# A change to a kernel

A Trainium2 kernel in Tile for eight cores. Each change is traced through the code before it is run; then its result is given, and at the end why.

## The inputs

From the reference program:

~~~python
kernel_name = 'mk_xattn_ffn_d1_seqx_r4_bb3742'
~~~

The reference program's inputs, by name, type and shape, before any split over the cores:

~~~text
x: bfloat16 [4, 512, 512]
ctx_512: bfloat16 [4, 512, 128]
L0_xattn_W0: bfloat16 [8, 128, 64]
L0_xattn_a_self0: bfloat16 [8, 64]
L0_xattn_a_neigh0: bfloat16 [8, 64]
L0_xattn_b0: bfloat16 [8, 64]
L0_xattn_W1: bfloat16 [8, 512, 64]
L0_xattn_a_self1: bfloat16 [8, 64]
L0_xattn_a_neigh1: bfloat16 [8, 64]
L0_xattn_b1: bfloat16 [8, 64]
L0_ffn_gate_w: bfloat16 [16, 512]
L0_ffn_expert_up_w: bfloat16 [16, 704, 512]
L0_ffn_expert_down_w: bfloat16 [16, 512, 352]
L0_ffn_shared_up_w: bfloat16 [1408, 512]
L0_ffn_shared_down_w: bfloat16 [512, 704]
~~~

## The kernel

This version passes the check below. Parts that the changes do not touch are left out, as marked.

~~~python
import concourse.bass as bass
import concourse.tile as tile
from concourse import mybir
from concourse.masks import make_identity
from contextlib import ExitStack
from concourse.libnrt import PhysicalAddress, get_dma_mask_from_physical, logical_to_physical_core_id
F32 = mybir.dt.float32
BF = mybir.dt.bfloat16
I32 = mybir.dt.int32
U32 = mybir.dt.uint32
ACT = mybir.ActivationFunctionType
ALU = mybir.AluOpType
AX = mybir.AxisListType
GROUPS = [4, 4, 4, 2, 1, 1]
def input_shard_spec():
    return {
        "x": (("core_a", "core_b"), None, None),
        "ctx_512": (("core_a", "core_b"), None, None),
    }
def kernel(tc, ins, outs):
    nc = tc.nc
    x = ins["x"]
    ctx = ins["ctx_512"]
    out = outs[0]
    V = nc.vector
    S = nc.scalar
    T = nc.tensor
    with ExitStack() as es:
# ... lines 29 to 32 left out
        acc = [psA.tile([128, 512], F32, name=f"acc{t}") for t in range(2)]
        U = [psA.tile([128, 2, 256], F32, name=f"U{c}") for c in range(3)]
        M = [psA.tile([128, 512], F32, name=f"M{k}") for k in range(3)]
        gbanks = [u[:].rearrange("p a b -> p (a b)") for u in U] + [m[:] for m in M]
        gcount = [0]
        def gbank():
            gcount[0] += 1
            return gbanks[(gcount[0] - 1) % 6]
        ges = ExitStack()
        gpool = ges.enter_context(tc.sbuf_pool(name="gat", bufs=1))
        tpool = ges.enter_context(tc.sbuf_pool(name="tmp", bufs=2))
        xt = gpool.tile([128, 4, 512], BF, name="xt")
        for t in range(4):
            nc.scalar.dma_start(out=xt[:, t, :], in_=x[0, t * 128:(t + 1) * 128, :])
        ctxn = gpool.tile([128, 4, 128], BF, name="ctxn")
        nc.sync.dma_start(out=ctxn[:], in_=ctx[0].rearrange("(c p) f -> p c f", p=128))
        w0 = gpool.tile([128, 8, 64], BF, name="w0")
        nc.sync.dma_start(out=w0[:], in_=ins["L0_xattn_W0"].rearrange("h f o -> f h o"))
        bb = gpool.tile([1, 2, 512], BF, name="bb")
        nc.sync.dma_start(out=bb[:, 0], in_=ins["L0_xattn_b0"].rearrange("h o -> (h o)").unsqueeze(0))
        nc.sync.dma_start(out=bb[:, 1], in_=ins["L0_xattn_b1"].rearrange("h o -> (h o)").unsqueeze(0))
        gwn = gpool.tile([16, 512], BF, name="gwn")
        nc.sync.dma_start(out=gwn[:], in_=ins["L0_ffn_gate_w"][:, :])
        w1 = gpool.tile([128, 8, 4, 64], BF, name="w1")
        nc.sync.dma_start(out=w1[:], in_=ins["L0_xattn_W1"].rearrange("h (p c) o -> p h c o", c=4))
        av = gpool.tile([8, 2, 2, 64], BF, name="av")
        for l in range(2):
            for k, nm in enumerate(("self", "neigh")):
                nc.scalar.dma_start(out=av[:, l, k, :], in_=ins[f"L0_xattn_a_{nm}{l}"][:, :])
        pid = nc.sync.partition_id()
        offs = (pid % 2) * 256
        xo = ppool.tile([128, 2, 512], BF, name="xo")
        nc.sync.dma_start(out=xo[:], in_=x[0, bass.ds(offs, 256), :].rearrange("(t p) d -> p t d", p=128))
        offpe = (nc.tensor.partition_id() % 2) * 256
        su = wpool.tile([128, 4, 1408], BF, name="su")
        sd = wpool.tile([128, 6, 512], BF, name="sd")
        nc.sync.dma_start_transpose(out=su[:], in_=ins["L0_ffn_shared_up_w"][:, :])
        for i in range(2):
            nc.sync.dma_start_transpose(out=sd[:, 3 * i:3 * i + 2, :], in_=ins["L0_ffn_shared_down_w"][:, 352 * i:352 * i + 256])
            nc.sync.dma_start_transpose(out=sd[:, 3 * i + 2:3 * i + 3, :], in_=ins["L0_ffn_shared_down_w"][:, 352 * i + 224:352 * i + 352])
        eus, eds, where = [], [], []
        uw, dw = ins["L0_ffn_expert_up_w"], ins["L0_ffn_expert_down_w"]
        def load_group(pool, gi):
            e0 = sum(GROUPS[:gi])
            k = GROUPS[gi]
            eu = pool.tile([128, 4, k * 704], BF, name=f"eu{gi}")
            ed = pool.tile([128, 3, k * 512], BF, name=f"ed{gi}")
            nc.sync.dma_start_transpose(out=eu[:], in_=uw[e0:e0 + k].rearrange("e h d -> (e h) d"))
            dv = dw[e0:e0 + k].rearrange("e d h -> (e d) h")
            nc.sync.dma_start_transpose(out=ed[:, 0:2, :], in_=dv[:, 0:256])
            nc.sync.dma_start_transpose(out=ed[:, 2:3, :], in_=dv[:, 224:352])
            eus.append(eu)
            eds.append(ed)
            where.extend((gi, j) for j in range(k))
        for gi in range(2):
            load_group(wpool, gi)
        zz = cpool.tile([128, 512], BF, name="zz")
        nc.gpsimd.memset(zz[:], 0.0)
        ident = cpool.tile([128, 128], BF, name="ident")
        make_identity(nc, ident[:])
        ones = cpool.tile([128, 128], BF, name="ones")
        nc.gpsimd.memset(ones[:], 1.0)
        onesf = cpool.tile([1, 128], F32, name="onesf")
        nc.gpsimd.memset(onesf[:], 1.0)
        identf = cpool.tile([128, 128], F32, name="identf")
        nc.gpsimd.tensor_copy(identf[:], ident[:])
        triu = cpool.tile([128, 128], BF, name="triu")
        nc.gpsimd.affine_select(out=triu[:], in_=ones[:], pattern=[[1, 128]], compare_op=ALU.is_gt,
                                fill=0.0, base=0, channel_multiplier=-1)
        iota1 = cpool.tile([128, 256], BF, name="iota1")
        nc.gpsimd.iota(iota1[:], [[1, 256]], base=1, channel_multiplier=0, allow_small_or_imprecise_dtypes=True)
        iota16 = cpool.tile([128, 16], F32, name="iota16")
        nc.gpsimd.iota(iota16[:], [[1, 16]], base=0, channel_multiplier=0, allow_small_or_imprecise_dtypes=True)
        m32 = cpool.tile([128, 1], F32, name="m32")
        nc.gpsimd.memset(m32[:], 1.0)
        nc.gpsimd.memset(m32[0:32], 0.0)
        low = cpool.tile([128, 4, 4], F32, name="low")
# ... lines 110 to 112 left out
        y = ppool.tile([128, 2, 512], F32, name="y")
        xn = ppool.tile([128, 2, 512], BF, name="xn")
        xnT = ppool.tile([128, 4, 256], BF, name="xnT")
        posm = ppool.tile([128, 2, 16], F32, name="posm")
        cw = ppool.tile([128, 2, 16], F32, name="cw")
        ci = ppool.tile([1, 2, 16], I32, name="ci")
        sgu = [ppool.tile([128, 3, 2, 256], BF, name=f"sgu{k}") for k in range(2)]
        xgs = [ppool.tile([128, 4, 256], BF, name=f"xg{k}") for k in range(2)]
        Ps = [ppool.tile([128, 2, 256], BF, name=f"P{k}") for k in range(2)]
        yys = [ppool.tile([128, 2, 512], BF, name=f"yy{k}") for k in range(2)]
# ... lines 123 to 127 left out
        oh = gpool.tile([128, 4, 512], BF, name="oh")
        ohT = gpool.tile([128, 4, 512], BF, name="ohT")
        zT = gpool.tile([128, 512], BF, name="zT")
        h = gpool.tile([128, 4, 4, 128], BF, name="h")
        gT = gpool.tile([128, 4, 256], BF, name="gT")
        gw = gpool.tile([128, 4, 16], F32, name="gw")
        gwb = gpool.tile([128, 4, 16], BF, name="gwb")
        csb = gpool.tile([128, 16], F32, name="csb")
        junk = gpool.tile([128, 512], BF, name="junk")
        xm4 = gpool.tile([128, 4], F32, name="xm4")
        xs2 = gpool.tile([128, 4], F32, name="xs2")
        ssq = gpool.tile([128, 2, 4], F32, name="ssq")
        viol = gpool.tile([128, 2], F32, name="viol")
        flag = gpool.tile([1, 1], I32, name="flag")
        def warm(n):
            for _ in range(n):
                T.matmul(acc[1][:], lhsT=zz[:, 0:128], rhs=zz[:], start=True, stop=True)
        def elu_act(ps):
            r = tpool.tile([128, 512], F32, name="elu_r")
            S.activation(out=r[:], in_=ps, func=ACT.Relu, scale=-1.0)
            S.activation(out=r[:], in_=r[:], func=ACT.Exp, scale=-1.0)
            return r
        ms_ = tc.manual_schedule(engines={mybir.EngineType.PE, mybir.EngineType.Activation, mybir.EngineType.DVE, mybir.EngineType.Pool})
        es.enter_context(ms_)
        dgs, zps, hps, rel = {}, {}, {}, {}
        def stA(t):
            mx = tpool.tile([128, 8], F32, name="mx")
            V.max(out=mx[:], in_=xt[:, t, :])
            nc.gpsimd.tensor_copy(xm4[:, t:t + 1], mx[:, 0:1])
            cnt = tpool.tile([128, 1], F32, name="cnt")
            V.tensor_scalar(out=oh[:, t, :], in0=xt[:, t, :], scalar1=mx[:, 0:1], scalar2=0.0,
                            op0=ALU.is_equal, op1=ALU.add, accum_out=cnt[:])
            rc = tpool.tile([128, 1], F32, name="rc")
            V.reciprocal(rc[:], cnt[:])
            dg = tpool.tile([128, 128], BF, name="dg")
            V.tensor_scalar(out=dg[:], in0=ident[:], scalar1=rc[:], scalar2=None, op0=ALU.mult)
            dgs[t] = dg
        def stB(t):
            b = gbank()
            for c in range(4):
                T.matmul(b[:, c * 128:(c + 1) * 128], lhsT=oh[:, t, c * 128:(c + 1) * 128], rhs=dgs[t][:], start=True, stop=True)
            S.copy(ohT[:, :, t * 128:(t + 1) * 128], b.rearrange("p (a b) -> p a b", a=4))
        def stC(t):
            b = gbank()
            for c in range(4):
                T.matmul(b[:, 0:128], lhsT=ctxn[:, c, :], rhs=ohT[:, c, t * 128:(t + 1) * 128], start=(c == 0), stop=(c == 3))
            V.tensor_copy(zT[:, t * 128:(t + 1) * 128], b[:, 0:128])
        def stD(t):
            b = gbank()
            T.matmul(b, lhsT=ones[0:1, :], rhs=bb[:, 0], start=True, stop=False)
            T.matmul(b, lhsT=zT[:, t * 128:(t + 1) * 128], rhs=w0[:].rearrange("p h o -> p (h o)"), start=False, stop=True)
            rel[t] = (elu_act(b), b)
        def stE(t):
            r, b = rel[t]
            V.scalar_tensor_tensor(out=h[:, t].rearrange("q c p -> q p c"), in0=r[:].rearrange("q (p c) -> q p c", c=4),
                                   scalar=-1.0, in1=b.rearrange("q (p c) -> q p c", c=4), op0=ALU.add, op1=ALU.max)
        for t in range(4):
            S.activation(out=junk[:], in_=xt[:, t, :], func=ACT.Square, accum_out=xs2[:, t:t + 1])
        warm(14)
        stA(0)
        stB(0)
        stA(1)
        warm(1)
        stC(0)
        stB(1)
        stD(0)
        stA(2)
        stC(1)
        stB(2)
        stD(1)
        stE(0)
        stA(3)
        stC(2)
        stB(3)
        stD(2)
        stE(1)
        stC(3)
        b = gbank()
        for c in range(4):
            T.matmul(b[:, c * 16:(c + 1) * 16], lhsT=gwn[:, c * 128:(c + 1) * 128], rhs=ident[:16, :16], start=True, stop=True)
        stD(3)
        stE(2)
        S.copy(gw[:].rearrange("p a b -> p (a b)"), b[:, 0:64])
        S.copy(gwb[:].rearrange("p a b -> p (a b)"), b[:, 0:64])
        wsq = gpool.tile([128, 8, 4, 64], BF, name="wsq")
        w0sq = gpool.tile([128, 512], BF, name="w0sq")
        asq = gpool.tile([8, 2, 128], F32, name="asq")
        an2 = gpool.tile([8, 2], F32, name="an2")
        wn2 = gpool.tile([1, 2, 8], F32, name="wn2")
        kk = gpool.tile([1, 2], F32, name="kk")
        kb = gpool.tile([128, 2], F32, name="kb")
        S.activation(out=wsq[:].rearrange("p h c o -> p (h c o)"), in_=w1[:].rearrange("p h c o -> p (h c o)"), func=ACT.Square)
        S.activation(out=w0sq[:], in_=w0[:].rearrange("p h o -> p (h o)"), func=ACT.Square)
        S.activation(out=asq[:].rearrange("p l f -> p (l f)"), in_=av[:].rearrange("p l k o -> p (l k o)"), func=ACT.Square)
        for c in range(4):
            S.activation(out=junk[:, 0:128], in_=ctxn[:, c, :], func=ACT.Square, accum_out=ssq[:, 0, c:c + 1])
        bw = [gbank(), gbank()]
        def norms():
            T.matmul(bw[0][0:1, :], lhsT=ones[:, 0:1], rhs=w0sq[:], start=True, stop=True)
            for c in range(4):
                T.matmul(bw[1][0:1, :].rearrange("p (h o) -> p h o", o=64), lhsT=ones[:, 0:1], rhs=wsq[:, :, c, :], start=(c == 0), stop=(c == 3))
            for l in range(2):
                V.tensor_reduce(out=wn2[:, l], in_=bw[l][0:1, :].rearrange("p (h o) -> p h o", o=64), axis=AX.X, op=ALU.add)
            V.tensor_reduce(out=an2[:], in_=asq[:], axis=AX.X, op=ALU.add)
        def check1():
            b = gbank()
            for l in range(2):
                T.matmul(b[0:1, 8 * l:8 * l + 8], lhsT=an2[:, l:l + 1], rhs=identf[0:8, 0:8], start=True, stop=True)
            V.tensor_tensor(out=wn2[:].rearrange("p l h -> p (l h)"), in0=wn2[:].rearrange("p l h -> p (l h)"), in1=b[0:1, 0:16], op=ALU.mult)
            V.tensor_reduce(out=kk[:], in_=wn2[:], axis=AX.X, op=ALU.max)
            return b
        def check1b(b):
            T.matmul(b[:, 16:18], lhsT=onesf[:], rhs=kk[:], start=True, stop=True)
            V.tensor_copy(kb[:], b[:, 16:18])
        def check2():
            bnd = tpool.tile([128, 2, 4], F32, name="bnd")
            V.tensor_tensor(out=bnd[:], in0=ssq[:], in1=kb[:].unsqueeze(2).to_broadcast([128, 2, 4]), op=ALU.mult)
            yield
            V.tensor_tensor(out=cl[:], in0=cl[:], in1=cr[:], op=ALU.is_lt)
            yield
            V.tensor_reduce(out=viol[:, 1:2], in_=bnd[:].rearrange("p l t -> p (l t)"), axis=AX.X, op=ALU.max)
            yield
            V.tensor_reduce(out=viol[:, 0:1], in_=cl[:].rearrange("p k t -> p (k t)"), axis=AX.X, op=ALU.add)
            yield
            V.tensor_scalar(out=viol[:, 1:2], in0=viol[:, 1:2], scalar1=117000.0, scalar2=viol[:, 0:1], op0=ALU.is_gt, op1=ALU.add)
            b = gbank()
            T.matmul(b[0:1, 32:33], lhsT=viol[:, 1:2], rhs=onesc[:], start=True, stop=True)
            yield
            yield
            yield
            V.tensor_scalar(out=flag[:], in0=b[0:1, 32:33], scalar1=0.0, scalar2=None, op0=ALU.add)
        onesc = gpool.tile([128, 1], F32, name="onesc")
        G = nc.gpsimd
        G.memset(onesc[:], 1.0)
        p1 = gpool.tile([128, 4], F32, name="p1")
        p2 = gpool.tile([128, 4], F32, name="p2")
        cl = gpool.tile([128, 2, 4], F32, name="cl")
        cr = gpool.tile([128, 2, 4], F32, name="cr")
        half_ = gpool.tile([128, 4, 256], F32, name="half_")
# ... lines 267 to 272 left out
        G.tensor_scalar(out=p1[:], in0=xs1, scalar1=1.0 / 512, scalar2=None, op0=ALU.mult)
        G.tensor_tensor(out=p2[:], in0=xm4[:], in1=p1[:], op=ALU.subtract)
        G.tensor_tensor(out=p1[:], in0=p1[:], in1=p1[:], op=ALU.mult)
        G.tensor_scalar(out=xs2[:], in0=xs2[:], scalar1=1.0001 / 512, scalar2=None, op0=ALU.mult)
        G.tensor_tensor(out=p1[:], in0=xs2[:], in1=p1[:], op=ALU.subtract)
        G.tensor_scalar(out=cr[:, 0], in0=p1[:], scalar1=3.7, scalar2=3.7e-5, op0=ALU.mult, op1=ALU.add)
        G.tensor_tensor(out=cl[:, 0], in0=p2[:], in1=p2[:], op=ALU.mult)
        G.tensor_tensor(out=cl[:, 1], in0=xm4[:], in1=xm4[:], op=ALU.mult)
        G.tensor_scalar(out=cr[:, 1], in0=cl[:, 0], scalar1=2.0 ** -14, scalar2=None, op0=ALU.mult)
        gp = [gbank(), gbank()]
        for c in range(4):
            if c == 3:
                stE(3)
            for f in range(4):
                T.matmul(gp[f // 2][:, (f % 2) * 256:(f % 2 + 1) * 256], lhsT=h[:, c, f, :], rhs=ohT[:, c, bass.ds(offpe, 256)],
                         start=(c == 0 and f % 2 == 0), stop=(c == 3), skip_group_check=True)
        for f in range(2):
            (S.copy if f else V.tensor_copy)(gT[:, 2 * f:2 * f + 2, :].rearrange("p a b -> p (a b)"), gp[f])
        b = gbank()
        for c in range(4):
            T.matmul(b[:, 0:16], lhsT=ones[:], rhs=gwb[:, c, :], start=(c == 0), stop=(c == 3))
        S.copy(csb[:], b[:, 0:16])
        for c in range(4):
            S.activation(out=junk[:].rearrange("q (c p) -> q c p", c=4), in_=h[:, c], func=ACT.Square, accum_out=ssq[:, 1, c:c + 1])
        norms()
        bk = check1()
        ops_ = [gbank(), gbank()]
        for t in range(2):
            T.matmul(ops_[t], lhsT=ones[0:1, :], rhs=bb[:, 1], start=True, stop=False)
        mv = tpool.tile([128, 2, 2], F32, name="mv")
        ve = tpool.tile([128, 2], F32, name="ve")
        rs = tpool.tile([128, 2], F32, name="rs")
        sh = tpool.tile([128, 2], I32, name="sh")
        q = tpool.tile([128, 2], F32, name="q")
        u = tpool.tile([128, 2, 2], F32, name="u")
        nmean = tpool.tile([128, 2], F32, name="nmean")
        nb = tpool.tile([128, 2], F32, name="nb")
        v = tpool.tile([128, 2, 16], F32, name="v")
        rb = gbank()
        raws = [rb[:, 0:16], rb[:, 16:32]]
        yTs = []
        def l1a(t):
            for f in range(4):
                T.matmul(ops_[t].rearrange("q (h o) -> q h o", o=64), lhsT=gT[:, f, t * 128:(t + 1) * 128], rhs=w1[:, :, f, :], start=False, stop=(f == 3))
            r = elu_act(ops_[t])
            e1 = tpool.tile([128, 512], F32, name="e1")
            V.scalar_tensor_tensor(out=e1[:], in0=r[:], scalar=-1.0, in1=ops_[t], op0=ALU.add, op1=ALU.max)
            V.tensor_tensor(out=y[:, t, :], in0=e1[:], in1=xo[:, t, :], op=ALU.add)
            st = tpool.tile([128, 6], F32, name="st")
            V.bn_stats(out=st[:], in_=y[:, t, :])
            V.bn_aggr(out=mv[:, t], in_=st[:])
        def l1b(t):
            yp = gbank()
            for c in range(4):
                T.transpose(yp[:, c * 128:(c + 1) * 128], y[:, t, c * 128:(c + 1) * 128], identf[:])
            yT = tpool.tile([128, 4, 128], F32, name="yT")
            S.copy(yT[:].rearrange("p a b -> p (a b)"), yp)
            yTs.append(yT)
        def l1c(t):
            raw = raws[t]
            for c in range(4):
                T.matmul(raw, lhsT=yTs[t][:, c, :], rhs=gw[:, c, :], start=(c == 0), stop=(c == 3))
        l1a(0)
        check1b(bk)
        l1a(1)
        warm(2)
        l1b(0)
        warm(6)
        l1b(1)
        l1c(0)
        warm(3)
        l1c(1)
        def newton(fill):
            V.tensor_scalar(out=nmean[:], in0=mv[:, :, 0], scalar1=-1.0, scalar2=None, op0=ALU.mult)
            next(fill, None)
            V.tensor_scalar(out=ve[:], in0=mv[:, :, 1], scalar1=1e-5, scalar2=None, op0=ALU.add)
            next(fill, None)
            V.tensor_scalar(out=sh[:], in0=ve[:].bitcast(I32), scalar1=1, scalar2=None, op0=ALU.logical_shift_right)
            next(fill, None)
            V.tensor_scalar(out=rs[:].bitcast(I32), in0=sh[:], scalar1=-1.0, scalar2=float(0x5f3759df), op0=ALU.mult, op1=ALU.add)
            next(fill, None)
            V.tensor_tensor(out=q[:], in0=rs[:], in1=rs[:], op=ALU.mult)
            next(fill, None)
            V.tensor_tensor(out=q[:], in0=q[:], in1=ve[:], op=ALU.mult)
            next(fill, None)
            V.scalar_tensor_tensor(out=u[:, :, 0], in0=q[:], scalar=3.0, in1=rs[:], op0=ALU.subtract, op1=ALU.mult)
            next(fill, None)
            V.tensor_tensor(out=q[:], in0=u[:, :, 0], in1=u[:, :, 0], op=ALU.mult)
            next(fill, None)
            V.tensor_tensor(out=q[:], in0=q[:], in1=ve[:], op=ALU.mult)
            next(fill, None)
            V.scalar_tensor_tensor(out=u[:, :, 1], in0=q[:], scalar=12.0, in1=u[:, :, 0], op0=ALU.subtract, op1=ALU.mult)
            next(fill, None)
            V.tensor_scalar(out=rs[:], in0=u[:, :, 1], scalar1=0.0625, scalar2=None, op0=ALU.mult)
            next(fill, None)
            V.tensor_tensor(out=nb[:], in0=nmean[:], in1=rs[:], op=ALU.mult)
            next(fill, None)
            for _ in fill:
                pass
        def post(raws):
            for t in range(2):
                V.scalar_tensor_tensor(out=v[:, t], in0=csb[:], scalar=nmean[:, t:t + 1], in1=raws[t], op0=ALU.mult, op1=ALU.add)
            S.activation(out=xn[:, 0, :], in_=y[:, 0, :], func=ACT.Identity, scale=rs[:, 0:1], bias=nb[:, 0:1])
            V.tensor_scalar(out=xn[:, 1, :], in0=y[:, 1, :], scalar1=rs[:, 1:2], scalar2=nb[:, 1:2], op0=ALU.mult, op1=ALU.add)
            warm(3)
            for t in range(2):
                b = gbank()
                for c in range(4):
                    T.matmul(b[:, c * 128:(c + 1) * 128], lhsT=xn[:, t, c * 128:(c + 1) * 128], rhs=ident[:], start=True, stop=True)
                S.copy(xnT[:, :, t * 128:(t + 1) * 128], b.rearrange("p (a b) -> p a b", a=4))
            gs = tpool.tile([128, 2, 4], F32, name="gs")
            V.tensor_reduce(out=gs[:], in_=v[:].rearrange("p t (g k) -> p t g k", g=4), axis=AX.X, op=ALU.max)
            ga = gs[:].unsqueeze(2).to_broadcast([128, 2, 4, 4])
            gb = gs[:].unsqueeze(3).to_broadcast([128, 2, 4, 4])
            g1 = tpool.tile([128, 2, 4, 4], F32, name="g1")
            g2 = tpool.tile([128, 2, 4, 4], F32, name="g2")
            vm = tpool.tile([128, 2], F32, name="vm")
            nm = tpool.tile([128, 2], F32, name="nm")
            V.tensor_tensor(out=g2[:], in0=ga, in1=gb, op=ALU.is_ge)
            V.tensor_tensor(out=g1[:], in0=ga, in1=gb, op=ALU.is_gt)
            V.tensor_reduce(out=vm[:], in_=gs[:], axis=AX.X, op=ALU.max)
            V.tensor_tensor(out=g2[:], in0=g2[:], in1=low[:].unsqueeze(1).to_broadcast([128, 2, 4, 4]), op=ALU.mult)
            V.scalar_tensor_tensor(out=nm[:], in0=vm[:], scalar=-1.0, in1=rs[:], op0=ALU.mult, op1=ALU.mult)
            V.tensor_tensor(out=g1[:], in0=g1[:], in1=g2[:], op=ALU.max)
            rank = tpool.tile([128, 8], F32, name="rank")
            V.tensor_reduce(out=rank[:], in_=g1[:].rearrange("p t g k -> p (t g) k"), axis=AX.X, op=ALU.add)
            V.tensor_scalar(out=rank[:], in0=rank[:], scalar1=2.0, scalar2=-1e30, op0=ALU.is_ge, op1=ALU.mult)
            ms = tpool.tile([128, 2, 16], F32, name="ms")
            V.tensor_tensor(out=ms[:].rearrange("p t (g k) -> p (t g) k", g=4), in0=rank[:].unsqueeze(2).to_broadcast([128, 8, 4]),
                            in1=v[:].rearrange("p t (g k) -> p (t g) k", g=4), op=ALU.add)
            em = tpool.tile([128, 2, 8], F32, name="em")
            ei = tpool.tile([128, 2, 8], U32, name="ei")
# ... lines 405 to 408 left out
            eif = tpool.tile([128, 2, 4], F32, name="eif")
            V.tensor_copy(eif[:], ei[:, :, 0:4])
            ohe = tpool.tile([128, 2, 4, 16], F32, name="ohe")
            V.tensor_tensor(out=ohe[:].rearrange("p t k e -> p (t k) e"), in0=iota16[:].unsqueeze(1).to_broadcast([128, 8, 16]),
                            in1=eif[:].rearrange("p t k -> p (t k)").unsqueeze(2).to_broadcast([128, 8, 16]), op=ALU.is_equal)
            mask = tpool.tile([128, 2, 16], BF, name="mask")
            with nc.allow_low_precision("0/1 values"):
                V.tensor_reduce(out=mask[:], in_=ohe[:].rearrange("p t k e -> p t e k"), axis=AX.X, op=ALU.add)
            s = tpool.tile([128, 2, 16], F32, name="s")
            Z = tpool.tile([128, 2], F32, name="Z")
            for t in range(2):
                S.activation(out=s[:, t], in_=v[:, t], func=ACT.Exp, scale=rs[:, t:t + 1], bias=nm[:, t:t + 1], accum_out=Z[:, t:t + 1])
            pos = M[2][:, 0:32].rearrange("p (t e) -> p t e", t=2)
            ncp = M[1][0:1, 0:16]
            def slots():
                T.matmul(pos[:, 0, :], lhsT=triu[:], rhs=mask[:, 0], start=True, stop=True)
                T.matmul(pos[:, 1, :], lhsT=ones[:], rhs=mask[:, 0], start=True, stop=False)
                T.matmul(pos[:, 1, :], lhsT=triu[:], rhs=mask[:, 1], start=False, stop=True)
                for t in range(2):
                    T.matmul(ncp, lhsT=ones[:, 0:1], rhs=mask[:, t], start=(t == 0), stop=(t == 1))
                V.scalar_tensor_tensor(out=posm[:], in0=pos, scalar=1.0, in1=mask[:], op0=ALU.add, op1=ALU.mult)
                c2 = tpool.tile([1, 16], F32, name="c2")
                V.tensor_scalar(out=ci[:, 0], in0=ncp, scalar1=1.0, scalar2=None, op0=ALU.max)
                V.tensor_scalar(out=c2[:], in0=ncp, scalar1=128.0, scalar2=511.0, op0=ALU.is_gt, op1=ALU.mult)
                V.tensor_scalar(out=ci[:, 1], in0=c2[:], scalar1=1.0, scalar2=None, op0=ALU.add)
                wsum = tpool.tile([128, 2], F32, name="wsum")
                V.tensor_tensor(out=cw[:], in0=s[:], in1=mask[:], op=ALU.mult)
                V.tensor_reduce(out=wsum[:], in_=cw[:], axis=AX.X, op=ALU.add)
                V.scalar_tensor_tensor(out=wsum[:], in0=Z[:], scalar=1e-20, in1=wsum[:], op0=ALU.mult, op1=ALU.add)
                V.reciprocal(wsum[:], wsum[:])
                V.tensor_tensor(out=cw[:], in0=cw[:], in1=wsum[:].unsqueeze(2).to_broadcast([128, 2, 16]), op=ALU.mult)
            warm(4)
            slots()
        newton(check2())
        def slow():
            with tc.sbuf_pool(name="slow", bufs=1) as sp:
                eps = sp.tile([128, 1], F32, name="eps")
                V.memset(eps[:], 1e-5)
                Mb = sp.tile([128, 512], F32, name="Mb")
                ee = sp.tile([128, 512], F32, name="ee")
                e2 = sp.tile([128, 512], F32, name="e2")
                al = sp.tile([128, 512], BF, name="al")
                alT = sp.tile([128, 4, 128], BF, name="alT")
                aB = sp.tile([128, 2, 512], BF, name="aB")
                at = sp.tile([128, 2, 4, 8], F32, name="at")
                atT = sp.tile([8, 512], F32, name="atT")
                srow = sp.tile([8, 8, 128], F32, name="srow")
                V.memset(srow[:], 1.0)
                nc.gpsimd.affine_select(out=srow[:], in_=srow[:], pattern=[[-1, 8], [0, 128]], compare_op=ALU.is_equal,
                                        fill=0.0, base=0, channel_multiplier=1)
                st = sp.tile([128, 6], F32, name="st_s")
                ms4 = sp.tile([128, 4, 2], F32, name="ms4")
                small = sp.tile([128, 4], F32, name="small")
                r1 = sp.tile([128, 64], F32, name="r1")
                small8 = sp.tile([128, 8], F32, name="small8")
                mst = sp.tile([128, 2], F32, name="mst")
                sr1 = sp.tile([8, 128], F32, name="sr1")
# ... lines 466 to 473 left out
                for l in range(2):
# ... lines 475 to 493 left out
                    with tc.For_i(0, 4) as t:
# ... lines 495 to 498 left out
                        with tc.For_i(0, 8) as hd:
# ... lines 500 to 510 left out
                            for c in range(4):
                                T.matmul(pb[:, c * 128:(c + 1) * 128], lhsT=al[:, c * 128:(c + 1) * 128], rhs=ident[:], start=True, stop=True)
                            V.tensor_copy(alT[:].rearrange("p a b -> p (a b)"), pb)
                            po = pc[:, 0:64]
                            T.matmul(po, lhsT=ones[0:1, :], rhs=bb[:, l, bass.ds(hd * 64, 64)], start=True, stop=False)
                            for c in range(4):
                                T.matmul(po, lhsT=alT[:, c, :], rhs=feat[:, c, bass.ds(hd * 64, 64)], start=False, stop=(c == 3))
                            S.activation(out=r1[:], in_=po, func=ACT.Relu, scale=-1.0)
                            S.activation(out=r1[:], in_=r1[:], func=ACT.Exp, scale=-1.0)
                            if l == 0:
                                V.scalar_tensor_tensor(out=h[:, bass.ds(t, 1), :, bass.ds(hd * 16, 16)].rearrange("q a c p -> q (a p) c"),
                                                       in0=r1[:].rearrange("q (p c) -> q p c", c=4), scalar=-1.0,
                                                       in1=po.rearrange("q (p c) -> q p c", c=4), op0=ALU.add, op1=ALU.max)
                            else:
                                V.scalar_tensor_tensor(out=hv[:, bass.ds(t, 1), bass.ds(hd * 64, 64)].rearrange("q a f -> q (a f)"),
                                                       in0=r1[:], scalar=-1.0, in1=po, op0=ALU.add, op1=ALU.max)
                offv = (nc.vector.partition_id() % 2) * 2
                for t in range(2):
                    V.tensor_tensor(out=y[:, t, :].unsqueeze(1), in0=hv[:, bass.ds(offv + t, 1), :], in1=xo[:, t, :].unsqueeze(1), op=ALU.add)
                    V.bn_stats(out=st[:], in_=y[:, t, :])
                    V.bn_aggr(out=mv[:, t], in_=st[:])
                    yp = (pa, pb)[t]
                    for c in range(4):
                        T.transpose(yp[:, c * 128:(c + 1) * 128], y[:, t, c * 128:(c + 1) * 128], identf[:])
                    S.copy(yTs[t][:].rearrange("p a b -> p (a b)"), yp)
                for t in range(2):
                    l1c(t)
                newton(iter(()))
        fl = nc.values_load(flag[0:1, 0:1], engines=[mybir.EngineType.PE, mybir.EngineType.Activation, mybir.EngineType.DVE, mybir.EngineType.Pool, mybir.EngineType.SP],
                            skip_runtime_bounds_check_because="compared with zero only")
        with tc.If(fl > 0):
            slow()
        post(raws)
        ges.close()
        wpool2 = es.enter_context(tc.sbuf_pool(name="wts2", bufs=1, reuse_waits="tile"))
        for gi in range(2, len(GROUPS)):
# ... lines 547 to 549 left out
        def bank():
            mi[0] += 1
            return M[mi[0] % 3]
        OC = [0, 128, 224]
        def glu(c, a, par, rA=None):
            sg, uc = sgu[par][:, c, 0, :], sgu[par][:, c, 1, :]
            fa = (lambda ap: ap.shape_from_register(rA)) if rA is not None else (lambda ap: ap)
            S.activation(out=fa(sg), in_=fa(U[c][:, 0, :]), func=ACT.Silu)
            if c == 2:
                S.activation(out=fa(uc), in_=fa(U[c][:, 1, :]), func=ACT.Copy, scale=m32[:])
            else:
                S.activation(out=fa(uc), in_=fa(U[c][:, 1, :]), func=ACT.Copy)
            V.tensor_tensor(out=a[:, c], in0=sg, in1=uc, op=ALU.mult)
        def sup(i):
            a = fp.tile([128, 3, 256], BF, name="a")
            for c in range(3):
                for gu in range(2):
                    r0 = 352 * i + OC[c] + 704 * gu
                    for d in range(4):
                        T.matmul(U[c][:, gu, :], lhsT=su[:, d, r0:r0 + 128], rhs=xnT[:, d, :], start=(d == 0), stop=(d == 3))
                glu(c, a, i)
            return a
        def sdown(i, a):
            for t in range(2):
                for c in range(3):
                    T.matmul(acc[t][:], lhsT=a[:, c, t * 128:(t + 1) * 128], rhs=sd[:, 3 * i + c, :],
                             start=(i == 0 and c == 0), stop=False, skip_group_check=True)
        def reg(eng, which, e, idx):
            hi = 512 if which else 256
            _, (r,) = nc.values_load_multi_w_load_instructions(
                ci[0:1, which, e:e + 1], engines=[eng.engine], min_val=1, max_val=hi,
                skip_runtime_bounds_check_because="counts of 256 tokens, clamped to at least 1 where they are made")
            sr = eng.shape_register(idx)
            eng.move_shape([sr], [[(1, r)]])
            return sr
        def prep(e):
            n_pe = reg(T, 0, e, 2 * e)
            n_dve = reg(V, 0, e, e)
            P = Ps[e % 2]
            dgw = fp.tile([128, 2, 128], BF, name="dgw")
            for t in range(2):
                nc.gpsimd.tensor_scalar(out=dgw[:, t, :], in0=ident[:], scalar1=cw[:, t, e:e + 1], scalar2=None, op0=ALU.mult)
                V.tensor_scalar(out=P[:, t, :], in0=iota1[:], scalar1=posm[:, t, e:e + 1], scalar2=None, op0=ALU.is_equal)
            return n_pe, n_dve, dgw
        def gather(e, pr):
# ... lines 595 to 609 left out
            PT = fp.tile([128, 2, 256], BF, name="PT", bufs=3)
            V.tensor_copy(PT[:].rearrange("p a b -> p (a b)"), b[:])
            return PT
        def eup(e, pr):
# ... lines 614 to 618 left out
            a = fp.tile([128, 3, 256], BF, name="a")
# ... lines 620 to 642 left out
        def scat(e, m_pe, PT):
            yy = yys[e % 2]
            for t in range(2):
                T.matmul(acc[t][:], lhsT=PT[:, 0, t * 128:(t + 1) * 128], rhs=yy[:, 0], start=False, stop=False, skip_group_check=True)
                T.matmul(acc[t][:].shape_from_register(m_pe), lhsT=PT[:, 1, t * 128:(t + 1) * 128],
                         rhs=yy[:, 1].shape_from_register(m_pe), start=False, stop=(e == 15), skip_group_check=True)
# ... lines 649 to 652 left out
        PT = gather(0, pr)
# ... lines 654 to 656 left out
        for e in range(16):
# ... lines 658 to 665 left out
            PT = nPT
        scat(*late)
        mine = fp.tile([128, 2, 512], BF, name="mine", bufs=1)
# ... lines 669 to 690 left out
~~~

## The check

Each version is built for the chip and then run in the instruction-level simulator with its race detector on. The run must end, and the outputs must be finite and agree with the reference within bounds. A version can fail by a data race, a semaphore race, a deadlock, NaN or inf, wrong values, a read of memory that it has not written, or a refusal by the build. The simulator fills memory that was never written with NaN and refuses most reads of bytes that still belong to an earlier tile. Tile gives a tile its slot at its first write; tiles of one tag take their slots in the order in which the code first writes them, while other ready work may be reordered; a deadlock over slots is found when the kernel is built.

## Change 1, to the kernel above

~~~diff
--- before.py
+++ after.py
@@ -58,7 +58,7 @@
         av = gpool.tile([8, 2, 2, 64], BF, name="av")
         for l in range(2):
             for k, nm in enumerate(("self", "neigh")):
-                nc.scalar.dma_start(out=av[:, l, k, :], in_=ins[f"L0_xattn_a_{nm}{l}"][:, :])
+                nc.sync.dma_start(out=av[:, l, k, :], in_=ins[f"L0_xattn_a_{nm}{l}"][:, :])
         pid = nc.sync.partition_id()
         offs = (pid % 2) * 256
         xo = ppool.tile([128, 2, 512], BF, name="xo")
@@ -133,6 +133,13 @@
         gw = gpool.tile([128, 4, 16], F32, name="gw")
         gwb = gpool.tile([128, 4, 16], BF, name="gwb")
         csb = gpool.tile([128, 16], F32, name="csb")
+        wsq = gpool.tile([128, 8, 4, 64], BF, name="wsq")
+        w0sq = gpool.tile([128, 512], BF, name="w0sq")
+        asq = gpool.tile([8, 2, 128], F32, name="asq")
+        an2 = gpool.tile([8, 2], F32, name="an2")
+        wn2 = gpool.tile([1, 2, 8], F32, name="wn2")
+        kk = gpool.tile([1, 2], F32, name="kk")
+        kb = gpool.tile([128, 2], F32, name="kb")
         junk = gpool.tile([128, 512], BF, name="junk")
         xm4 = gpool.tile([128, 4], F32, name="xm4")
         xs2 = gpool.tile([128, 4], F32, name="xs2")
@@ -149,6 +156,13 @@
             return r
         ms_ = tc.manual_schedule(engines={mybir.EngineType.PE, mybir.EngineType.Activation, mybir.EngineType.DVE, mybir.EngineType.Pool})
         es.enter_context(ms_)
+        OC = [0, 128, 224]
+        def sup_mm(i, cs):
+            for c in cs:
+                for gu in range(2):
+                    r0 = 352 * i + OC[c] + 704 * gu
+                    for d in range(4):
+                        T.matmul(U[c][:, gu, :], lhsT=su[:, d, r0:r0 + 128], rhs=xnT[:, d, :], start=(d == 0), stop=(d == 3))
         dgs, zps, hps, rel = {}, {}, {}, {}
         def stA(t):
             mx = tpool.tile([128, 8], F32, name="mx")
@@ -181,54 +195,58 @@
             r, b = rel[t]
             V.scalar_tensor_tensor(out=h[:, t].rearrange("q c p -> q p c"), in0=r[:].rearrange("q (p c) -> q p c", c=4),
                                    scalar=-1.0, in1=b.rearrange("q (p c) -> q p c", c=4), op0=ALU.add, op1=ALU.max)
-        for t in range(4):
+        def sqx(t):
             S.activation(out=junk[:], in_=xt[:, t, :], func=ACT.Square, accum_out=xs2[:, t:t + 1])
+        def sqh(c):
+            S.activation(out=junk[:].rearrange("q (c p) -> q c p", c=4), in_=h[:, c], func=ACT.Square, accum_out=ssq[:, 1, c:c + 1])
+        for c in range(4):
+            S.activation(out=junk[:, 0:128], in_=ctxn[:, c, :], func=ACT.Square, accum_out=ssq[:, 0, c:c + 1])
+        sqx(0)
         warm(14)
         stA(0)
         stB(0)
         stA(1)
+        warm(3)
+        stC(0)
         warm(1)
-        stC(0)
         stB(1)
         stD(0)
+        warm(1)
         stA(2)
         stC(1)
+        warm(1)
         stB(2)
         stD(1)
         stE(0)
         stA(3)
+        warm(1)
         stC(2)
+        warm(1)
         stB(3)
         stD(2)
+        sqx(1)
         stE(1)
+        V.tensor_tensor(out=w0sq[:], in0=w0[:].rearrange("p h o -> p (h o)"), in1=w0[:].rearrange("p h o -> p (h o)"), op=ALU.mult)
+        warm(1)
         stC(3)
         b = gbank()
         for c in range(4):
             T.matmul(b[:, c * 16:(c + 1) * 16], lhsT=gwn[:, c * 128:(c + 1) * 128], rhs=ident[:16, :16], start=True, stop=True)
         stD(3)
         stE(2)
+        S.activation(out=asq[:].rearrange("p l f -> p (l f)"), in_=av[:].rearrange("p l k o -> p (l k o)"), func=ACT.Square)
         S.copy(gw[:].rearrange("p a b -> p (a b)"), b[:, 0:64])
         S.copy(gwb[:].rearrange("p a b -> p (a b)"), b[:, 0:64])
-        wsq = gpool.tile([128, 8, 4, 64], BF, name="wsq")
-        w0sq = gpool.tile([128, 512], BF, name="w0sq")
-        asq = gpool.tile([8, 2, 128], F32, name="asq")
-        an2 = gpool.tile([8, 2], F32, name="an2")
-        wn2 = gpool.tile([1, 2, 8], F32, name="wn2")
-        kk = gpool.tile([1, 2], F32, name="kk")
-        kb = gpool.tile([128, 2], F32, name="kb")
-        S.activation(out=wsq[:].rearrange("p h c o -> p (h c o)"), in_=w1[:].rearrange("p h c o -> p (h c o)"), func=ACT.Square)
-        S.activation(out=w0sq[:], in_=w0[:].rearrange("p h o -> p (h o)"), func=ACT.Square)
-        S.activation(out=asq[:].rearrange("p l f -> p (l f)"), in_=av[:].rearrange("p l k o -> p (l k o)"), func=ACT.Square)
-        for c in range(4):
-            S.activation(out=junk[:, 0:128], in_=ctxn[:, c, :], func=ACT.Square, accum_out=ssq[:, 0, c:c + 1])
+        V.tensor_tensor(out=wsq[:].rearrange("p h c o -> p (h c o)"), in0=w1[:].rearrange("p h c o -> p (h c o)"), in1=w1[:].rearrange("p h c o -> p (h c o)"), op=ALU.mult)
         bw = [gbank(), gbank()]
         def norms():
             T.matmul(bw[0][0:1, :], lhsT=ones[:, 0:1], rhs=w0sq[:], start=True, stop=True)
             for c in range(4):
                 T.matmul(bw[1][0:1, :].rearrange("p (h o) -> p h o", o=64), lhsT=ones[:, 0:1], rhs=wsq[:, :, c, :], start=(c == 0), stop=(c == 3))
+        def norms_v():
+            V.tensor_reduce(out=an2[:], in_=asq[:], axis=AX.X, op=ALU.add)
             for l in range(2):
                 V.tensor_reduce(out=wn2[:, l], in_=bw[l][0:1, :].rearrange("p (h o) -> p h o", o=64), axis=AX.X, op=ALU.add)
-            V.tensor_reduce(out=an2[:], in_=asq[:], axis=AX.X, op=ALU.add)
         def check1():
             b = gbank()
             for l in range(2):
@@ -250,12 +268,9 @@
             V.tensor_reduce(out=viol[:, 0:1], in_=cl[:].rearrange("p k t -> p (k t)"), axis=AX.X, op=ALU.add)
             yield
             V.tensor_scalar(out=viol[:, 1:2], in0=viol[:, 1:2], scalar1=117000.0, scalar2=viol[:, 0:1], op0=ALU.is_gt, op1=ALU.add)
-            b = gbank()
-            T.matmul(b[0:1, 32:33], lhsT=viol[:, 1:2], rhs=onesc[:], start=True, stop=True)
-            yield
-            yield
-            yield
-            V.tensor_scalar(out=flag[:], in0=b[0:1, 32:33], scalar1=0.0, scalar2=None, op0=ALU.add)
+            T.matmul(rb[0:1, 64:65], lhsT=viol[:, 1:2], rhs=onesc[:], start=True, stop=True)
+        def check3():
+            V.tensor_scalar(out=flag[:], in0=rb[0:1, 64:65], scalar1=0.0, scalar2=None, op0=ALU.add)
         onesc = gpool.tile([128, 1], F32, name="onesc")
         G = nc.gpsimd
         G.memset(onesc[:], 1.0)
@@ -273,33 +288,38 @@
         G.tensor_scalar(out=p1[:], in0=xs1, scalar1=1.0 / 512, scalar2=None, op0=ALU.mult)
         G.tensor_tensor(out=p2[:], in0=xm4[:], in1=p1[:], op=ALU.subtract)
         G.tensor_tensor(out=p1[:], in0=p1[:], in1=p1[:], op=ALU.mult)
+        gp = [gbank(), gbank()]
+        for c in range(4):
+            if c == 3:
+                norms()
+                stE(3)
+            for f in range(4):
+                T.matmul(gp[f // 2][:, (f % 2) * 256:(f % 2 + 1) * 256], lhsT=h[:, c, f, :], rhs=ohT[:, c, bass.ds(offpe, 256)],
+                         start=(c == 0 and f % 2 == 0), stop=(c == 3), skip_group_check=True)
+            if c < 2:
+                sqh(c)
+        for f in range(2):
+            (S.copy if f else V.tensor_copy)(gT[:, 2 * f:2 * f + 2, :].rearrange("p a b -> p (a b)"), gp[f])
+        b = gbank()
+        for c in range(4):
+            T.matmul(b[:, 0:16], lhsT=ones[:], rhs=gwb[:, c, :], start=(c == 0), stop=(c == 3))
+        S.copy(csb[:], b[:, 0:16])
+        sqh(2)
+        sqh(3)
+        sqx(2)
+        sqx(3)
         G.tensor_scalar(out=xs2[:], in0=xs2[:], scalar1=1.0001 / 512, scalar2=None, op0=ALU.mult)
         G.tensor_tensor(out=p1[:], in0=xs2[:], in1=p1[:], op=ALU.subtract)
         G.tensor_scalar(out=cr[:, 0], in0=p1[:], scalar1=3.7, scalar2=3.7e-5, op0=ALU.mult, op1=ALU.add)
         G.tensor_tensor(out=cl[:, 0], in0=p2[:], in1=p2[:], op=ALU.mult)
         G.tensor_tensor(out=cl[:, 1], in0=xm4[:], in1=xm4[:], op=ALU.mult)
         G.tensor_scalar(out=cr[:, 1], in0=cl[:, 0], scalar1=2.0 ** -14, scalar2=None, op0=ALU.mult)
-        gp = [gbank(), gbank()]
-        for c in range(4):
-            if c == 3:
-                stE(3)
-            for f in range(4):
-                T.matmul(gp[f // 2][:, (f % 2) * 256:(f % 2 + 1) * 256], lhsT=h[:, c, f, :], rhs=ohT[:, c, bass.ds(offpe, 256)],
-                         start=(c == 0 and f % 2 == 0), stop=(c == 3), skip_group_check=True)
-        for f in range(2):
-            (S.copy if f else V.tensor_copy)(gT[:, 2 * f:2 * f + 2, :].rearrange("p a b -> p (a b)"), gp[f])
-        b = gbank()
-        for c in range(4):
-            T.matmul(b[:, 0:16], lhsT=ones[:], rhs=gwb[:, c, :], start=(c == 0), stop=(c == 3))
-        S.copy(csb[:], b[:, 0:16])
-        for c in range(4):
-            S.activation(out=junk[:].rearrange("q (c p) -> q c p", c=4), in_=h[:, c], func=ACT.Square, accum_out=ssq[:, 1, c:c + 1])
-        norms()
-        bk = check1()
+        norms_v()
         ops_ = [gbank(), gbank()]
         for t in range(2):
             T.matmul(ops_[t], lhsT=ones[0:1, :], rhs=bb[:, 1], start=True, stop=False)
-        mv = tpool.tile([128, 2, 2], F32, name="mv")
+        var2 = tpool.tile([128, 2], F32, name="var2")
+        s1 = tpool.tile([128, 2], F32, name="s1")
         ve = tpool.tile([128, 2], F32, name="ve")
         rs = tpool.tile([128, 2], F32, name="rs")
         sh = tpool.tile([128, 2], I32, name="sh")
@@ -317,10 +337,10 @@
             r = elu_act(ops_[t])
             e1 = tpool.tile([128, 512], F32, name="e1")
             V.scalar_tensor_tensor(out=e1[:], in0=r[:], scalar=-1.0, in1=ops_[t], op0=ALU.add, op1=ALU.max)
-            V.tensor_tensor(out=y[:, t, :], in0=e1[:], in1=xo[:, t, :], op=ALU.add)
-            st = tpool.tile([128, 6], F32, name="st")
-            V.bn_stats(out=st[:], in_=y[:, t, :])
-            V.bn_aggr(out=mv[:, t], in_=st[:])
+            V.scalar_tensor_tensor(out=y[:, t, :], in0=e1[:], scalar=1.0, in1=xo[:, t, :], op0=ALU.mult, op1=ALU.add, accum_out=s1[:, t:t + 1])
+            V.tensor_scalar(out=nmean[:, t:t + 1], in0=s1[:, t:t + 1], scalar1=-1.0 / 512, scalar2=None, op0=ALU.mult)
+        def sqy(t):
+            S.activation(out=junk[:], in_=y[:, t, :], func=ACT.Square, bias=nmean[:, t:t + 1], accum_out=var2[:, t:t + 1])
         def l1b(t):
             yp = gbank()
             for c in range(4):
@@ -333,19 +353,18 @@
             for c in range(4):
                 T.matmul(raw, lhsT=yTs[t][:, c, :], rhs=gw[:, c, :], start=(c == 0), stop=(c == 3))
         l1a(0)
+        bk = check1()
+        l1a(1)
         check1b(bk)
-        l1a(1)
+        sqy(0)
+        warm(1)
+        l1b(0)
         warm(2)
-        l1b(0)
-        warm(6)
+        sqy(1)
         l1b(1)
         l1c(0)
-        warm(3)
-        l1c(1)
         def newton(fill):
-            V.tensor_scalar(out=nmean[:], in0=mv[:, :, 0], scalar1=-1.0, scalar2=None, op0=ALU.mult)
-            next(fill, None)
-            V.tensor_scalar(out=ve[:], in0=mv[:, :, 1], scalar1=1e-5, scalar2=None, op0=ALU.add)
+            V.tensor_scalar(out=ve[:], in0=var2[:], scalar1=1.0 / 512, scalar2=1e-5, op0=ALU.mult, op1=ALU.add)
             next(fill, None)
             V.tensor_scalar(out=sh[:], in0=ve[:].bitcast(I32), scalar1=1, scalar2=None, op0=ALU.logical_shift_right)
             next(fill, None)
@@ -369,7 +388,7 @@
             next(fill, None)
             for _ in fill:
                 pass
-        def post(raws):
+        def post(raws, mid):
             for t in range(2):
                 V.scalar_tensor_tensor(out=v[:, t], in0=csb[:], scalar=nmean[:, t:t + 1], in1=raws[t], op0=ALU.mult, op1=ALU.add)
             S.activation(out=xn[:, 0, :], in_=y[:, 0, :], func=ACT.Identity, scale=rs[:, 0:1], bias=nb[:, 0:1])
@@ -437,9 +456,11 @@
                 V.scalar_tensor_tensor(out=wsum[:], in0=Z[:], scalar=1e-20, in1=wsum[:], op0=ALU.mult, op1=ALU.add)
                 V.reciprocal(wsum[:], wsum[:])
                 V.tensor_tensor(out=cw[:], in0=cw[:], in1=wsum[:].unsqueeze(2).to_broadcast([128, 2, 16]), op=ALU.mult)
-            warm(4)
+            mid()
             slots()
         newton(check2())
+        l1c(1)
+        check3()
         def slow():
             with tc.sbuf_pool(name="slow", bufs=1) as sp:
                 eps = sp.tile([128, 1], F32, name="eps")
@@ -528,7 +549,9 @@
                 for t in range(2):
                     V.tensor_tensor(out=y[:, t, :].unsqueeze(1), in0=hv[:, bass.ds(offv + t, 1), :], in1=xo[:, t, :].unsqueeze(1), op=ALU.add)
                     V.bn_stats(out=st[:], in_=y[:, t, :])
-                    V.bn_aggr(out=mv[:, t], in_=st[:])
+                    V.bn_aggr(out=mst[:], in_=st[:])
+                    V.tensor_scalar(out=nmean[:, t:t + 1], in0=mst[:, 0:1], scalar1=-1.0, scalar2=None, op0=ALU.mult)
+                    V.tensor_scalar(out=var2[:, t:t + 1], in0=mst[:, 1:2], scalar1=512.0, scalar2=None, op0=ALU.mult)
                     yp = (pa, pb)[t]
                     for c in range(4):
                         T.transpose(yp[:, c * 128:(c + 1) * 128], y[:, t, c * 128:(c + 1) * 128], identf[:])
@@ -540,7 +563,7 @@
                             skip_runtime_bounds_check_because="compared with zero only")
         with tc.If(fl > 0):
             slow()
-        post(raws)
+        post(raws, lambda: sup_mm(0, (0, 1)))
         ges.close()
         wpool2 = es.enter_context(tc.sbuf_pool(name="wts2", bufs=1, reuse_waits="tile"))
         for gi in range(2, len(GROUPS)):
@@ -550,7 +573,6 @@
         def bank():
             mi[0] += 1
             return M[mi[0] % 3]
-        OC = [0, 128, 224]
         def glu(c, a, par, rA=None):
             sg, uc = sgu[par][:, c, 0, :], sgu[par][:, c, 1, :]
             fa = (lambda ap: ap.shape_from_register(rA)) if rA is not None else (lambda ap: ap)
@@ -563,10 +585,8 @@
         def sup(i):
             a = fp.tile([128, 3, 256], BF, name="a")
             for c in range(3):
-                for gu in range(2):
-                    r0 = 352 * i + OC[c] + 704 * gu
-                    for d in range(4):
-                        T.matmul(U[c][:, gu, :], lhsT=su[:, d, r0:r0 + 128], rhs=xnT[:, d, :], start=(d == 0), stop=(d == 3))
+                if i > 0 or c == 2:
+                    sup_mm(i, (c,))
                 glu(c, a, i)
             return a
         def sdown(i, a):
~~~

### Trace

1. Hunks in order.
 - The `av` DMAs move from `nc.scalar` to `nc.sync`.
 - Seven gpool tiles (`wsq` to `kb`) are declared earlier, with the same shapes.
 - `OC` and the new `sup_mm` are placed early; `sup_mm` writes `U[c]`.
 - `sqx` and `sqh` split the Square loops (`xs2`, `ssq`, `junk`), and the `warm` counts change.
 - `w0sq` and `wsq` move from ScalarE to VectorE.
 - `norms` is split, with its matmuls inside the gp loop and `norms_v` later.
 - `check2` loses its `gbank()` and puts the flag sum in `rb[0:1, 64:65]`; `check3` reads it.
 - `mv` and `st` give way to `s1`, `var2`, a direct `nmean` and `sqy`.
 - `check1` moves after `l1a(0)`, `check1b` after `l1a(1)`, and `l1c(1)` after `newton`.
 - `slow` writes `nmean` and `var2` through `mst`.
 - `post` takes `mid`, which runs `sup_mm(0, (0, 1))`; `sup(0)` skips those two.

2. The bank rotation decides most, so it is counted, with U0 U1 U2 M0 M1 M2 as numbers 1 to 6.
 - stB0 U0, stC0 U1, stB1 U2, stD0 M0, stC1 M1, stB2 M2.
 - stD1 U0, stC2 U1, stB3 U2, stD2 M0, stC3 M1, router transpose M2.
 - stD3 U0, `bw` U1 and U2, `gp` M0 and M1, csb M2.
 - `ops_` U0 and U1, `rb` U2, check1 M0, l1b M1 and M2, post U0 and U1.

3. Is a bank rewritten before its last read is coded? `gp[0]` takes M0 from stD(2), whose reader `stE(2)` stands before the gp loop. `ops_[0]` takes U0 from stD(3), whose reader `stE(3)` is at c == 3, earlier. `bw` on U1 and U2 is read in `norms_v()`, printed before `ops_ = [gbank(), gbank()]` and before `rb = gbank()`. check1 takes M0 after `gT` was copied out of `gp[0]`. Each overwrite follows the read in program order, so Tile's dependency tracking supplies the wait.

4. Do the norms matmuls disturb the open gp groups? The groups are open in M0 and M1 over c = 0..3; norms writes U1 and U2 at c == 3. The Trainium skill's PSUM page confines what a `first_mm` clears to the output's own bank and quadrants. The gp accumulation survives. The inputs `w0sq` and `wsq` are written by VectorE before this point.

5. U2 as `rb` now has three users: raw 0 in columns 0:16, raw 1 in 16:32, the flag in column 64. PE order is `l1c(0)` (four matmuls, closed), the flag matmul inside `newton(check2())`, then `l1c(1)`. Can the flag's start break a sum? If it fell between the matmuls of one raw group, it would clear that group's bits and lose a partial. It falls between two whole groups, and only bits are cleared, not data (same PSUM page). `l1c(1)` then clears the bits over column 64, but the flag value stays and is outside 16:32. `check3()` reads it afterwards, ordered by the bank dependency.

6. Does the generator still emit the flag matmul? `check2` has four yields; `newton` calls `next` eleven times, and then `for _ in fill` drains. The fifth `next` runs the final `tensor_scalar` and the matmul to the end; later calls return None. `rb` is assigned before that call, so the closure finds it. `flag` is written by `check3` before `values_load`.

7. The new statistics. `s1[:, t]` is the row sum of y from op1 add with accumulator; `nmean = -s1/512`. `sqy` gives the sum of (y + nmean)² in `var2`, and `ve = var2/512 + 1e-5`, which is the biased variance as `bn_aggr` gave it. `nmean` is written in `l1a(t)` before `sqy(t)` reads it as a [128,1] fp32 bias. In `slow`, `mst[:, 0:1]` negated goes to `nmean` and `mst[:, 1:2]` times 512 to `var2`, so the division returns the variance. `mst` is declared [128, 2] F32. The printed lines keep no use of `mv`; lines of `slow` that are left out cannot be checked for it.

8. Is every read preceded by its write?
 - `xs2` column 0 is written by `sqx(0)`, column 1 by `sqx(1)`, columns 2 and 3 just before Pool scales it.
 - `ssq[:, 0]` is filled at the head; `ssq[:, 1]` by `sqh(0..3)`, with `sqh(3)` after `stE(3)`. All precede `bnd`.
 - `asq` precedes `norms_v`, `an2` and `wn2` precede `check1`, and `kk` precedes `check1b`, which writes `kb`.

9. Could an engine wait on something coded later? Tag `elu_r` has two slots: stD(2) needs stE(0), stD(3) needs stE(1), l1a(0) needs stE(2), l1a(1) needs stE(3). Each is coded earlier. `dg` likewise: stA(2) follows stB(0), stA(3) follows stB(1). `yT` and `e1` have two uses each outside `slow`. The Pool's xs2 scaling now waits on ScalarE's `sqx(3)`, while ScalarE waits on VectorE's stE(3), which waits on nothing from that Pool work. No cycle forms.

10. Operands. `w0sq` and `wsq` products read bf16 from SBUF in one quadrant and write bf16; they are plain products, not reductions. `scalar_tensor_tensor` with `accum_out` is a new form; the Vector page says an op that also writes out its accumulator counts as two instructions but does not list this op. Both data inputs start at partition 0. The `av` loads are ordinary HWDGE loads on either queue, before the transposes.

11. `sup_mm(0, (0, 1))` writes U0 and U1 inside `post`, just after the banks of the two `xn` transposes. Those banks are U0 and U1 when `slow` takes no bank (its lines are left out); their copies into `xnT` precede `mid()`, and `xnT` is also the operand, so the order is forced. Within a bank, gu = 0 closes before gu = 1 starts. `slots` uses M1 and M2 only. Then `sup(0)` runs c = 2 into U2, whose raws were consumed at the head of `post`. Would anything reuse U0 or U1 before `glu(0)`? Printed `bank()` hands out M only; lines 649 to 652 are left out, so the call order there is not visible.

12. Space: `mv` and `st` leave tpool, and two [128,2] F32 tiles enter. The total does not grow.

13. Weighing: no printed line yields a fault. The riskiest new access is the flag in `rb` beside the two raw groups, closed by `l1c(0)` standing wholly before `newton(check2())` and `l1c(1)` wholly after. The remaining doubt is the accumulator form of step 10 and the unseen lines. The forecast is that the version passes.

Verdict before the run: it passes the check (chance of passing: 84 in 100).

### Result

The version passed the check.

## Why change 1 passed

A near version read memory that it had not written, or went out of bounds:

~~~text
concourse.bass_interp.WorkerFailure: Worker process crashed during simulation: 1 (exit code 1), 2 (exit code 1), 3 (exit code 1), 4 (exit code 1), 5 (exit code 1), 6 (exit code 1), 7 (exit code 1), 8 (exit code 1)
Worker 1 raised RuntimeError: Attempt to read data for sbuf tensor xs2_228 (id: 61) accessed memory that's partially uninitialized
(The other workers' errors are in this exception's `raised`, and on stderr.)
~~~

From that version to this one:

~~~diff
--- before.py
+++ after.py
@@ -289,10 +289,4 @@
         G.tensor_tensor(out=p2[:], in0=xm4[:], in1=p1[:], op=ALU.subtract)
         G.tensor_tensor(out=p1[:], in0=p1[:], in1=p1[:], op=ALU.mult)
-        G.tensor_scalar(out=xs2[:], in0=xs2[:], scalar1=1.0001 / 512, scalar2=None, op0=ALU.mult)
-        G.tensor_tensor(out=p1[:], in0=xs2[:], in1=p1[:], op=ALU.subtract)
-        G.tensor_scalar(out=cr[:, 0], in0=p1[:], scalar1=3.7, scalar2=3.7e-5, op0=ALU.mult, op1=ALU.add)
-        G.tensor_tensor(out=cl[:, 0], in0=p2[:], in1=p2[:], op=ALU.mult)
-        G.tensor_tensor(out=cl[:, 1], in0=xm4[:], in1=xm4[:], op=ALU.mult)
-        G.tensor_scalar(out=cr[:, 1], in0=cl[:, 0], scalar1=2.0 ** -14, scalar2=None, op0=ALU.mult)
         gp = [gbank(), gbank()]
         for c in range(4):
@@ -315,4 +309,10 @@
         sqx(2)
         sqx(3)
+        G.tensor_scalar(out=xs2[:], in0=xs2[:], scalar1=1.0001 / 512, scalar2=None, op0=ALU.mult)
+        G.tensor_tensor(out=p1[:], in0=xs2[:], in1=p1[:], op=ALU.subtract)
+        G.tensor_scalar(out=cr[:, 0], in0=p1[:], scalar1=3.7, scalar2=3.7e-5, op0=ALU.mult, op1=ALU.add)
+        G.tensor_tensor(out=cl[:, 0], in0=p2[:], in1=p2[:], op=ALU.mult)
+        G.tensor_tensor(out=cl[:, 1], in0=xm4[:], in1=xm4[:], op=ALU.mult)
+        G.tensor_scalar(out=cr[:, 1], in0=cl[:, 0], scalar1=2.0 ** -14, scalar2=None, op0=ALU.mult)
         norms_v()
         ops_ = [gbank(), gbank()]
~~~

The place that could most easily have broken is `xs2`. The change splits the old Square loop into four calls: `sqx(0)` before `warm(14)`, `sqx(1)` after `stD(2)`, and `sqx(2)`, `sqx(3)` after the `csb` copy. Each writes one column through `accum_out=xs2[:, t:t + 1]`, but Pool reads all four at once in `G.tensor_scalar(out=xs2[:], in0=xs2[:], ...)`.

What keeps it right is that this Pool line, with the five after it, now stands below `sqx(2)` and `sqx(3)`. The deciding rule is that dependencies follow the order in which the code issues accesses, so a read waits only for writes already coded.

The near version left those six lines above the `gp` loop. There only columns 0 and 1 had a coded writer. Its message names the tile, `xs2_228`, and says "partially uninitialized", which fits two columns of four. The message does not name the reading instruction, but only the first two of the six moved lines read `xs2`, and the first of them, the `G.tensor_scalar`, already reads all four columns. The diff between the two versions moves nothing but these six lines.

The moved lines add no cycle: ScalarE's squares wait for nothing that the six lines produce.

The trace in hindsight. Step 8 decided it: "columns 2 and 3 just before Pool scales it" is the fact that the near version violates, though step 13 ranked another access as riskiest. The recounts hold: four yields, eleven `next` calls, two slots for `elu_r`. Step 2's bank list from `gp` onward also rests on the left-out lines 267 to 272, assumed to take no bank, which the step does not say. Step 11 rested on left-out lines and said so. The result settles step 10's doubt for the build and the simulator: `scalar_tensor_tensor` with `accum_out` is accepted and the values agree. On the chip that form is not run.

To carry over. When a loop that fills a tile column by column is split and its calls are spread through the code, check that every whole-tile reader still stands after the last of those calls in code order.
